# A change to a kernel

A Trainium2 kernel in Tile. Each change is traced through the code before it is run; then its result is given, and at the end why.

## The inputs

From the reference program:

~~~python
kernel_name = 'mk_pixart_seq_d4_seqx_r8_29a4b3'
~~~

The reference program's inputs, by name, type and shape:

~~~text
x: float32 [128, 64, 128]
ctx_1024: float32 [128, 64, 128]
cond_1024: float32 [128, 128]
L0_xcond_Wq: float32 [128, 128]
L0_xcond_bq: float32 [128]
L0_xcond_Wkv: float32 [128, 256]
L0_xcond_bkv: float32 [256]
L0_xcond_Wp: float32 [128, 128]
L0_xcond_bp: float32 [128]
L0_xcond_Wss_q: float32 [128, 256]
L0_xcond_bss_q: float32 [256]
L0_xcond_Wss_kv: float32 [128, 256]
L0_xcond_bss_kv: float32 [256]
L1_xcond_W_mod: float32 [128, 768]
L1_xcond_b_mod: float32 [768]
L1_xcond_W_qkv: float32 [128, 384]
L1_xcond_b_qkv: float32 [384]
L1_xcond_W_proj: float32 [128, 128]
L1_xcond_b_proj: float32 [128]
L1_xcond_W_qc: float32 [128, 128]
L1_xcond_b_qc: float32 [128]
L1_xcond_W_kvc: float32 [128, 256]
L1_xcond_b_kvc: float32 [256]
L1_xcond_W_cproj: float32 [128, 128]
L1_xcond_b_cproj: float32 [128]
L1_xcond_W_mlp1: float32 [128, 512]
L1_xcond_b_mlp1: float32 [512]
L1_xcond_W_mlp2: float32 [512, 128]
L1_xcond_b_mlp2: float32 [128]
L2_xcond_w_ada: float32 [128, 1152]
L2_xcond_b_ada: float32 [1152]
L2_xcond_w_qkv: float32 [128, 384]
L2_xcond_b_qkv: float32 [384]
L2_xcond_w_so: float32 [128, 128]
L2_xcond_b_so: float32 [128]
L2_xcond_w_q: float32 [128, 128]
L2_xcond_b_q: float32 [128]
L2_xcond_w_kv: float32 [128, 256]
L2_xcond_b_kv: float32 [256]
L2_xcond_w_co: float32 [128, 128]
L2_xcond_b_co: float32 [128]
L2_xcond_w_m1: float32 [128, 1024]
L2_xcond_b_m1: float32 [1024]
L2_xcond_w_m2: float32 [512, 128]
L2_xcond_b_m2: float32 [128]
L3_xcond_adaln_w: float32 [128, 768]
L3_xcond_adaln_b: float32 [768]
L3_xcond_qkv_w: float32 [128, 384]
L3_xcond_qkv_b: float32 [384]
L3_xcond_sa_proj_w: float32 [128, 128]
L3_xcond_sa_proj_b: float32 [128]
L3_xcond_q_w: float32 [128, 128]
L3_xcond_q_b: float32 [128]
L3_xcond_kv_w: float32 [128, 256]
L3_xcond_kv_b: float32 [256]
L3_xcond_ca_proj_w: float32 [128, 128]
L3_xcond_ca_proj_b: float32 [128]
L3_xcond_fc1_w: float32 [128, 512]
L3_xcond_fc1_b: float32 [512]
L3_xcond_fc2_w: float32 [512, 128]
L3_xcond_fc2_b: float32 [128]
~~~

## The kernel

This version passes the check below. Parts that the changes do not touch are left out, as marked.

~~~python
import math
import random
from contextlib import ExitStack
import concourse.bass as bass
import concourse.tile as tile
from concourse import mybir
from concourse.masks import make_identity
from concourse._compat import with_exitstack
F32 = mybir.dt.float32
AF = mybir.ActivationFunctionType
ALU = mybir.AluOpType
AX = mybir.AxisListType
P = 128
B, S, D = 128, 64, 128
NH, HD = 16, 8
NG = 4
CB = 8
T = CB * S
NCHUNK = B // CB
NT = T // P
NPAIR = CB // 2
N_ATTN = 7
TOPK = 16
MLP = 512
LANES = 8
NJ = MLP // P
TRIES = 48
NSOME = 30
NQBD, NPROB, NVAL = 3, 8, 4
SCALE = 1.0 / math.sqrt(HD)
REC_HI, REC_LO = 2.0**64, 2.0**-100
GONE = -(2.0**126)
BIASES = [
# ... lines 34 to 43 left out
NBIAS = sum(n for _, n in BIASES)
CONDS = [
# ... lines 46 to 51 left out
WEIGHTS = [
# ... lines 53 to 63 left out
MIXED = {
# ... lines 65 to 68 left out
PLAIN = [
# ... lines 70 to 73 left out
GATES = [
# ... lines 75 to 82 left out
PE, DVE, ACT, POOL, SP = "PE", "DVE", "ACT", "POOL", "SP"
class Planned:
    def __init__(self, make, kind, turn):
        self.make, self.kind, self.turn = make, kind, turn
        self.real, self.writer, self.readers, self.ops, self.end = None, None, [], [], 0.0
        self.taken = False
    def __call__(self):
        if self.real is None:
            self.real = self.make()
        return self.real
class Operation:
    def __init__(self, engine, cost, latency, tiles, needs, give, bulk, table, small, within):
        self.engine, self.cost, self.latency = engine, cost, latency
        self.tiles, self.needs, self.give, self.bulk = tiles, needs, give, bulk
        self.table, self.small, self.within = table, small, within
        self.end, self.after = None, []
        self.missing = sum(d.end is None for d in needs)
        self.ready = 0.0
        for d in needs:
            d.after.append(self)
            if d.end is not None:
                self.ready = max(self.ready, d.end + (Plan.HOP if d.engine != engine else 0.0))
class Plan:
    SPARE = 4
    HOP = 150.0
    SWITCH = 1300.0
    IDLE = 1000.0
    SHAPE = 95.0
    BLOCK = 256
    FETCH = 3400.0
    def __init__(self, tc, slots, warm, seed):
        self.tc, self.last, self.warm, self.random = tc, {}, warm, random.Random(seed)
        self.size = slots
        self.free = {kind: [(0.0, k) for k in range(n)] for kind, n in slots.items()}
        self.made, self.next_turn = {}, {}
        self.engine_free = dict.fromkeys((PE, DVE, ACT, POOL, SP), 0.0)
        self.ops = None
        self.table = None
        self.small, self.blocks = 0, [(k, -self.FETCH) for k in range(0, self.BLOCK, 32)]
    def tile(self, make, kind, bufs=None):
        if kind not in self.free:
            self.free[kind] = [(0.0, k) for k in range(bufs)]
        turn = None
        if bufs is not None:
            turn = self.made.get(kind, 0)
            self.made[kind] = turn + 1
        return Planned(make, kind, turn)
    def kept(self, real):
        t = Planned(None, None, None)
        t.real, t.taken = real, True
        return t
    def op(self, engine, cost, outs, ins, give, latency=0.0, bulk=False, table=None, small=0, within=False):
        tiles = list(dict.fromkeys([*outs, *ins]))
        needs = {}
        for t in tiles:
            if t.writer is not None:
                needs[t.writer] = True
        for t in outs:
            needs.update(dict.fromkeys(t.readers))
        o = Operation(engine, cost * self.random.uniform(0.99, 1.01), latency, tiles, needs, give, bulk, table, small, within)
        for t in outs:
            t.writer, t.readers = o, []
        for t in ins:
            if t not in outs:
                t.readers.append(o)
        for t in tiles:
            t.ops.append(o)
        self.ops.append(o)
    def start(self, o, first=True):
        at = self.engine_free[o.engine]
        if o.table not in (None, self.table):
            at += self.SWITCH
        if o.engine == PE and bool(o.small) != bool(self.small):
            at += self.SHAPE
        at = max(at, o.ready)
        want = {}
        for t in o.tiles:
            if not t.taken:
                want.setdefault(t.kind, []).append(t)
        o.want = want
        if want:
            if o.engine == PE:
                seen = {o}
                for t in o.tiles:
                    if t.kind in self.PSUM and not t.taken and not all(self.led(p, seen, want) for p in t.ops):
                        return None
            for kind, tiles in want.items():
                if len(self.free[kind]) < len(tiles) + (0 if first or kind != "some" else self.SPARE):
                    return None
                if tiles[0].turn is not None:
                    first = self.next_turn.get(kind, 0)
                    if sorted(t.turn for t in tiles) != list(range(first, first + len(tiles))):
                        return None
            for t in o.tiles:
                if not t.taken:
                    at = max(at, sorted(self.free[t.kind])[want[t.kind].index(t)][0])
        if o.small:
            at += self.late(o, at)
        return at
    def late(self, o, at, keep=False):
        total = 0.0
        for k, (used, asked) in enumerate(self.blocks):
            waits, n = 0.0, o.small
            while used + n >= self.BLOCK:
                n -= self.BLOCK - used
                there = at + waits + o.cost * (1 - n / o.small)
                waits += max(0.0, asked + self.FETCH - there)
                used, asked = 0, max(there, asked + self.FETCH)
            total += waits
            if keep:
                self.blocks[k] = used + n, asked
        return total / len(self.blocks)
    PSUM = ("mm", "ps", "po")
    def led(self, p, seen, want):
        if p.end is not None or p in seen:
            return True
        if not all(self.led(d, seen, want) for d in p.needs):
            return False
        seen.add(p)
        for t in p.tiles:
            if not t.taken and t not in want.setdefault(t.kind, []):
                want[t.kind].append(t)
        return True
    def give_out(self, o, at):
        idle, fresh = at - self.engine_free[o.engine], None
        for t in [t for tiles in o.want.values() for t in tiles]:
            if not t.taken:
                t.taken = True
                slots = self.free[t.kind]
                empty, t.slot = min(slots)
                slots.remove(min(slots))
                if o.engine == PE and t.kind in self.PSUM:
                    idle, fresh = min(idle, at - empty), fresh or t
                if t.turn is not None:
                    self.next_turn[t.kind] = t.turn + 1
                if self.tc is not None:
                    t()
        if self.tc is not None:
            if fresh and idle > self.IDLE:
                self.in_turn(lambda: self.warm(fresh(), idle / 2))
            self.in_turn(o.give)
        self.table = o.table or self.table
        if o.engine == PE:
            self.small = o.small
            if o.small:
                self.late(o, at, True)
        self.engine_free[o.engine] = at + o.cost
        o.end = at + o.cost + o.latency
        for d in o.after:
            d.missing -= 1
            d.ready = max(d.ready, o.end + (self.HOP if d.engine != o.engine else 0.0))
        for t in o.tiles:
            t.end = max(t.end, o.end)
            if t.kind is not None and all(p.end is not None for p in t.ops):
                self.free[t.kind].append((t.end + self.HOP, t.slot))
    def in_turn(self, give):
        traced = self.tc.nc.cur_bb.bb.instructions
        n = len(traced)
        give()
        behind = mybir.DependencyInfo(mybir.DependencyClass.NoSync, mybir.DependencyReason.DATA)
        for i in self.tc.nc.cur_bb.bb.instructions[n:]:
            if i.engine in self.last:
                self.tc.add_manual_dep(i, self.last[i.engine], behind, reason="in turn")
            self.last[i.engine] = i.name
    WINDOW, AHEAD = 80, 40
    def run(self, lanes, count, ahead=()):
        todo = [[] for _ in lanes] + [[(count, o) for o in ahead]]
        chunk = 0
        while True:
            for n, write in enumerate(lanes):
                if len(todo[n]) <= self.AHEAD and chunk < count:
                    self.ops = []
                    write(chunk)
                    todo[n] += [(chunk, o) for o in self.ops]
                    chunk += 1
            best = None
            oldest = min((ops[0][0] for ops in todo if ops), default=None)
            for n, ops in enumerate(todo):
                for i, (c, o) in enumerate(ops[: self.WINDOW]):
                    if o.missing or best and max(o.ready, self.engine_free[o.engine]) > best[0][0]:
                        continue
                    at = self.start(o, c == oldest or o.within)
                    if at is not None and (best is None or (at, o.bulk, i, c) < best[0]):
                        best = (at, o.bulk, i, c), n, i, o
            if best is None:
                return math.inf if any(todo) else max(self.engine_free.values())
            (at, *_), n, i, o = best
            del todo[n][i]
            self.give_out(o, at)
@with_exitstack
def kernel_body(ctx: ExitStack, tc: tile.TileContext, ins: dict, out: bass.AP, nchunk: int = NCHUNK):
    nc = tc.nc
    const = ctx.enter_context(tc.tile_pool(name="const", bufs=1))
    ps_mm = ctx.enter_context(tc.tile_pool(name="ps_mm", bufs=3, space=bass.MemoryType.PSUM))
    ps_s = ctx.enter_context(tc.tile_pool(name="ps_s", bufs=2, space=bass.MemoryType.PSUM))
    ps_o = ctx.enter_context(tc.tile_pool(name="ps_o", bufs=1, space=bass.MemoryType.PSUM))
    def mm_tile(name):
        return ps_mm.tile([P, T], F32, tag="mm", name=name)
    def mixed(to, of):
        nc.vector.tensor_copy(
            to.rearrange("p (g d h) -> p g h d", g=NG, h=4), of.rearrange("p (g h d) -> p g h d", g=NG, h=4)
        )
    ident = const.tile([P, P], F32, name="ident")
    make_identity(nc, ident)
    ones = const.tile([P, P], F32, name="ones")
    nc.gpsimd.memset(ones, 1.0)
    minus_half = const.tile([P, NT], F32, name="minus_half")
    nc.gpsimd.memset(minus_half, -0.5)
    cond_in = const.tile([P, D], F32, name="cond_in")
    bias_in = const.tile([NBIAS, P], F32, name="bias_in")
    bias = const.tile([P, NBIAS], F32, name="bias")
    mixed_bias = const.tile([P, NBIAS], F32, name="mixed_bias")
    bm1h = const.tile([P, NJ], F32, name="bm1h")
    scT = const.tile([P, B], F32, name="scT")
    dram = ctx.enter_context(tc.tile_pool(name="dram", bufs=1, space=bass.MemoryType.DRAM))
    gates_dram = [dram.tile([B, 2, D], F32, name=f"gates{n}") for n in range(len(GATES))]
    mods, W, plain, col, at = {}, {}, {}, {}, 0
    for name, n in BIASES:
        col[name] = at
        at += n
    for key, _, _, kinds in CONDS:
        for i, kind in enumerate(kinds.split()):
            if kind in ("scale", "shift"):
                mods[key, i] = const.tile([P, B], F32, name=f"mod_{key}_{i}")
    for name, k, n in WEIGHTS:
        W[name] = const.tile([P, n] if k == 1 else [P, k, n], F32, name=f"w_{name}")
    for name, *_ in PLAIN:
        plain[name] = const.tile([P, D], F32, name=f"plain_{name}")
    def bvec(name, i=0):
        return bias[:, col[name] + i : col[name] + i + 1]
    def bmix(name):
        return mixed_bias[:, col[name] : col[name] + 1]
    def prepare(plan, pool, ready):
        plan.ops = []
        op = plan.op
        start = plan.kept(True)
        def scratch(width):
            t = plan.tile(lambda: pool[t.slot][:, :width], "some")
            return t
        def mm(name):
            return plan.tile(lambda: mm_tile(name), "mm")
        ci, bi, th, mb, ph, biases = plan.kept(True), plan.kept(True), scratch(D), scratch(P), mm("ph"), plan.kept(True)
        op(SP, 500, [ci], [], lambda: nc.sync.dma_start(out=cond_in, in_=ins["cond_1024"]), 2000)
        op(SP, 500, [bi], [], lambda: nc.sync.dma_start(out=bias_in, in_=ins["biases"]), 2000)
        op(DVE, 290, [mb], [bi], lambda: mixed(mb()[:NBIAS], bias_in))
        def turn_biases():
            nc.tensor.transpose(ph()[:, :NBIAS], bias_in, ident[:NBIAS, :NBIAS])
            nc.tensor.transpose(ph()[:, P : P + NBIAS], mb()[:NBIAS], ident[:NBIAS, :NBIAS])
        def keep_biases():
            nc.vector.tensor_copy(bias, ph()[:, :NBIAS])
            nc.vector.tensor_copy(mixed_bias, ph()[:, P : P + NBIAS])
            at = col["L2_xcond_b_m1"]
            nc.vector.tensor_scalar(bm1h, bias[:, at : at + NJ], 0.5, None, ALU.mult)
        op(PE, 400, [ph], [bi, mb], turn_biases)
        op(DVE, 600, [biases], [ph], keep_biases)
        pc = mm("pc")
        op(ACT, 320, [th], [ci], lambda: nc.scalar.activation(th(), cond_in, AF.Tanh, scale=0.5))
        def silu():
            nc.vector.scalar_tensor_tensor(th(), th(), 1.0, cond_in, ALU.add, ALU.mult)
            nc.vector.tensor_scalar_mul(th(), th(), 0.5)
        op(DVE, 520, [th], [th, ci], silu)
        op(PE, 220, [pc], [th], lambda: nc.tensor.transpose(pc()[:, :P], th(), ident))
        sc = plan.kept(True)
        op(DVE, 290, [sc], [pc], lambda: nc.vector.tensor_copy(scT, pc()[:, :P]))
        def spread_bias(p, bname, i, start):
            r = col[bname] + i
            nc.tensor.matmul(p, lhsT=ident[:NBIAS, r : r + 1].to_broadcast([NBIAS, P]), rhs=bias_in, start=start, stop=True)
        def added(p, w, b, bv):
            if w is not None:
                nc.tensor.matmul(p, lhsT=bvec(*bv).to_broadcast([P, P]), rhs=W[w], start=True, stop=False)
            spread_bias(p, b, 0, w is None)
        for layer in range(4):
            of, late = f"L{layer}", layer > 1
            dma, queue = (nc.sync, SP) if late else (nc.scalar, ACT)
            parts, weights = [], {}
            for key, wname, bname, kinds in CONDS:
                if not key.startswith(of):
                    continue
                kinds = kinds.split()
                for i0 in range(0, len(kinds), 4):
                    some = kinds[i0 : i0 + 4]
                    cw, p = scratch(len(some) * P), mm("pm")
                    cols = slice(i0 * P, (i0 + len(some)) * P)
                    op(queue, 450, [cw], [], lambda cw=cw, wname=wname, cols=cols: dma.dma_start(
                        out=cw(), in_=ins[wname][:, cols]
                    ), 3500, bulk=late)
                    those = [(i, kind) for i, kind in enumerate(some) if kind in ("scale", "shift")]
                    def products(p=p, cw=cw, those=those):
                        for i, _ in those:
                            nc.tensor.matmul(
                                p()[:, i * P : (i + 1) * P], lhsT=cw()[:, i * P : (i + 1) * P], rhs=scT, start=True, stop=True
                            )
                    def keep(p=p, those=those, key=key, i0=i0, bname=bname):
                        for i, kind in those:
                            b, one = bvec(bname, i0 + i), (1.0, ALU.add) if kind == "scale" else (None,)
                            nc.vector.tensor_scalar(mods[key, i0 + i], p()[:, i * P : (i + 1) * P], b, one[0], ALU.add, *one[1:])
                    done = plan.kept(True)
                    if those:
                        op(PE, 223 * len(those), [p], [cw, sc], products, bulk=late)
                        op(DVE, 350 * len(those), [done], [p, biases], keep, bulk=late)
                        parts.append(done)
                    weights[key, i0] = cw
            ready_w = {}
            for name, k, n in WEIGHTS:
                if not name.startswith(of):
                    continue
                m = MIXED.get(name, 0)
                ready_w[name] = whole = plan.kept(True)
                if m:
                    raw = scratch(m)
                    op(queue, 450, [raw], [], lambda raw=raw, name=name, m=m: dma.dma_start(
                        out=raw(), in_=ins[name][:, :m]
                    ), 3000, bulk=late)
                    def order(raw=raw, name=name, m=m):
                        for i in range(0, m, P):
                            mixed(W[name][:, i : i + P], raw()[:, i : i + P])
                    part = plan.kept(True)
                    op(DVE, 280 * m // P, [part], [raw], order, bulk=late)
                    parts.append(part)
                if m < n:
                    of_w, to = (ins[name][:, m:], W[name][:, m:]) if k == 1 else (
                        ins[name].rearrange("(k p) n -> p k n", p=P), W[name]
                    )
                    op(queue, 450, [whole], [], lambda of_w=of_w, to=to: dma.dma_start(out=to, in_=of_w), 3000, bulk=late)
                    parts.append(whole)
            for name, w, b, bv in PLAIN:
                if name.startswith(of):
                    p, done = mm("pb"), plan.kept(True)
                    op(PE, 450, [p], [ready_w[w], bi, biases], lambda p=p, w=w, b=b, bv=bv: added(p()[:, :D], w, b, bv), bulk=late)
                    op(ACT, 300, [done], [p], lambda p=p, name=name: nc.scalar.copy(plain[name], p()[:, :D]), bulk=late)
                    parts.append(done)
            for n, (key, i, w, b, bv) in enumerate(GATES):
                if key != of:
                    continue
                bname, kinds = next((bname, kinds.split()) for k, _, bname, kinds in CONDS if k == key)
                cw, g, p, done = weights[key, i - i % 4], scratch(2 * D), mm("pg"), plan.kept(True)
                def products(cw=cw, i=i, p=p, bname=bname, w=w, b=b, bv=bv):
                    nc.tensor.matmul(
                        p()[:, :D], lhsT=scT, rhs=cw()[:, i % 4 * P : (i % 4 + 1) * P], start=True, stop=False
                    )
                    spread_bias(p()[:, :D], bname, i, False)
                    added(p()[:, D : 2 * D], w, b, bv and bv)
                def keep(g=g, p=p, half=kinds[i] == "half"):
                    nc.vector.tensor_copy(g()[:, :D], p()[:, :D])
                    nc.vector.tensor_tensor(g()[:, D:], g()[:, :D], p()[:, D : 2 * D], ALU.mult)
                    if half:
                        nc.vector.tensor_scalar_mul(g()[:, :D], g()[:, :D], 0.5)
                op(PE, 900, [p], [cw, sc, bi, biases, *([ready_w[w]] if w else [])], products, bulk=late)
                op(DVE, 600, [g], [p], keep, bulk=late)
                op(SP, 400, [done], [g], lambda n=n, g=g: nc.sync.dma_start(
                    out=gates_dram[n].rearrange("b k d -> b (k d)"), in_=g()
                ), 2500, bulk=late)
                parts.append(done)
            op(SP, 1, [ready[layer]], parts, lambda: None)
        return plan.ops
    x_flat = ins["x"].rearrange("b s d -> (b s) d")
    c_flat = ins["ctx_1024"].rearrange("b s d -> (b s) d")
    o_flat = out.rearrange("b s d -> (b s) d")
    def by_batch(m, c):
        return m[:, c * CB : (c + 1) * CB].unsqueeze(2).to_broadcast([P, CB, S])
    def b3(t):
        return t.rearrange("p (b s) -> p b s", b=CB)
    HW = HD + 1
    def lane(n, plan, work, safe, acc, ready, vblocks, queries, pool):
        op, layer = plan.op, [0]
        def wop(engine, cost, outs, takes, *rest, **how):
            op(engine, cost, outs, [*takes, ready[layer[0]]], *rest, **how)
        def sb(shape, tag, bufs=1):
            name = f"{tag}{n}"
            return plan.tile(lambda: work.tile(shape, F32, tag=name, name=name, bufs=bufs), name, bufs)
        def mm(name):
            return plan.tile(lambda: mm_tile(name), "mm")
        def shared(shape, tag):
            return plan.tile(lambda: work.tile(shape, F32, tag=tag, name=tag, bufs=plan.size[tag]), tag)
        def some(shape):
            def make():
                a = pool[t.slot]
                return a.rearrange("p (a b) -> p a b", a=shape[1]) if len(shape) == 3 else (
                    a.rearrange("p (a b c) -> p a b c", a=shape[1], b=shape[2]) if len(shape) == 4 else a
                )
            t = plan.tile(make, "some")
            return t
        if not safe:
            sums = [plan.kept(a) for a in acc]
        def load(src, c, tag=None, behind=()):
            t = sb([P, NT, D], "x") if tag == "x" else some([P, NT, D])
            op(SP, 100, [t], behind, lambda: nc.sync.dma_start(
                out=t(), in_=src[c * T : (c + 1) * T, :].rearrange("(t p) d -> p t d", p=P)
            ), 4000)
            return t
        def flip(x, name):
            p = mm(name)
            def turn():
                for t in range(NT):
                    nc.tensor.transpose(p()[:, t * P : (t + 1) * P], x()[:, t, :], ident)
            op(PE, 460, [p], [x], turn)
            return p
        def moments(x):
            parts = sb([P, NT, 3], "parts")
            def stats():
                for t in range(0, NT, 2):
                    nc.vector.bn_stats(
                        parts()[:, t : t + 2, :].rearrange("p t k -> p (t k)"),
                        x()[:, t : t + 2, :].rearrange("p t d -> p d t"),
                    )
            op(DVE, 740, [parts], [x], stats)
            return parts
        def normal(x, mv, eps):
            rstd = sb([P, NT], "rstd", 2)
            op(DVE, 238, [rstd], [mv], lambda: nc.vector.tensor_scalar(
                rstd().unsqueeze(2), mv()[:, :, 2:3], 1.0 / D, eps, ALU.mult, ALU.add
            ))
            op(POOL, 1070, [rstd], [rstd], lambda: nc.gpsimd.tensor_tensor(rstd(), rstd(), minus_half, ALU.pow))
            xn = some([P, NT, D])
            def norm():
                for t in range(NT):
                    nc.vector.tensor_scalar(
                        xn()[:, t, :], x()[:, t, :], mv()[:, t, 1:2], rstd()[:, t : t + 1], ALU.subtract, ALU.mult
                    )
            op(DVE, 1480, [xn], [x, mv, rstd], norm)
            return flip(xn, "pn")
        def modulate(h, pn, scale, shift, c):
            wop(DVE, 690, [h], [pn], lambda: nc.vector.tensor_tensor(b3(h()), b3(pn()), by_batch(scale, c), ALU.mult))
            op(POOL, 1080, [h], [h], lambda: nc.gpsimd.tensor_tensor(b3(h()), b3(h()), by_batch(shift, c), ALU.add))
        def ln(x, eps, scale=None, shift=None, c=None):
            mv = moments(x)
            pn = normal(x, mv, eps)
            h = some([P, T])
            if scale is None:
                op(ACT, 585, [h], [pn], lambda: nc.scalar.copy(h(), pn()))
            else:
                modulate(h, pn, scale, shift, c)
            return h, mv
        def attention(hq, hkv, wq, bq, wk, wv, topk=False):
            taken = plan.kept(True)
            pk = mm("pk")
            wop(PE, 865, [pk], [hkv], lambda: nc.tensor.matmul(pk(), lhsT=wk, rhs=hkv(), start=True, stop=True))
            kT = some([P, T])
            op(ACT, 585, [kT], [pk], lambda: nc.scalar.copy(kT(), pk()))
            pq, qbd = mm("pq"), plan.tile(lambda: queries[qbd.slot], "qbd")
            wop(PE, 865, [pq, qbd, taken], [hq], lambda: nc.tensor.matmul(pq(), lhsT=wq, rhs=hq(), start=True, stop=True))
            qT = some([P, T])
            op(ACT, 590, [qT, qbd], [pq], lambda: nc.scalar.activation(qT(), pq(), AF.Identity, bias=bq))
            def spread():
                for j in range(4):
                    nc.sync.dma_start(out=qbd()[j::4, j, :], in_=qT()[j::4, :])
            op(SP, 2900, [qbd], [qT], spread, 2500)
            pv = mm("pv")
            vbuf = plan.tile(lambda: vblocks[vbuf.slot], "values")
            def values():
                for m in range(NPAIR):
                    cols = slice(m * P, (m + 1) * P)
                    nc.tensor.matmul(pv()[:, cols], lhsT=hkv()[:, cols], rhs=wv, start=True, stop=True)
            wop(PE, 900, [pv, vbuf], [hkv, taken], values)
            def keep():
                for b in range(2):
                    rows = slice(b * S, (b + 1) * S)
                    nc.scalar.copy(
                        vbuf()[rows, :, :, b, 0:HD],
                        pv()[rows].rearrange("p (m h d) -> p m h d", m=NPAIR, d=HD),
                    )
            op(ACT, 1200, [vbuf], [pv], keep)
            on = some([P, 2, 2, D])
            recs = sb([P, 2, NH, 2], "rec", 2)
            if topk and not safe:
                counts = sb([P, 8], "counts")
            def probs():
                return [shared([P, 2, 2, 4, S], "prob") for _ in range(2)]
            def weigh(quad):
                pscs = [plan.tile(lambda: ps_s.tile([P, 2, 2, 4 * S], F32, tag="ps", name="ps"), "ps") for _ in range(2)]
                def scores():
                    for u in range(2):
                        for b in range(2):
                            for g in range(NG):
                                bb = quad * 4 + u * 2 + b
                                rows, cols = slice(32 * g, 32 * g + 32), slice(bb * S, (bb + 1) * S)
                                nc.tensor.matmul(
                                    pscs[g // 2]()[b * S : (b + 1) * S, g % 2, u].rearrange("p (h q) -> p h q", h=4),
                                    lhsT=kT()[rows, cols],
                                    rhs=qbd()[rows, :, cols],
                                    start=True,
                                    stop=True,
                                )
                prs = probs()
                op(PE, 1050, [*pscs, *prs, taken], [kT, qbd], scores, small=64)
                for psc, pr in zip(pscs, prs):
                    op(ACT, 1020, [pr], [psc], lambda pr=pr, psc=psc: nc.scalar.activation(
# ... lines 570 to 573 left out
            def weigh_rows(i, prs):
                quad, gp = divmod(i, 2)
                psc = plan.tile(lambda: ps_s.tile([P, 2, 2, 2, 2, S], F32, tag="ps", name="ps"), "ps")
                def scores():
                    for u in range(2):
                        for k in range(2):
                            for b in range(2):
                                for e in range(2):
                                    for gi in range(2):
                                        g, bb = 2 * gp + gi, quad * 4 + u * 2 + b
                                        rows, cols = slice(32 * g, 32 * g + 32), slice(bb * S, (bb + 1) * S)
                                        nc.tensor.matmul(
                                            psc()[e * S : (e + 1) * S, gi, u, k, b],
                                            lhsT=qbd()[rows, 2 * k + e, cols],
                                            rhs=kT()[rows, cols],
                                            start=True,
                                            stop=True,
                                        )
                pr = prs[gp]
                op(PE, 1088, [psc] if gp else [psc, *prs, taken], [kT, qbd], scores, small=128, within=gp > 0)
                exs = []
                for half in range(2):
                    ex = some([P, 8, S])
                    def s8(half=half):
                        return psc().rearrange("p g u k b s -> p (g u k b) s")[:, 8 * half : 8 * half + 8]
# ... lines 599 to 613 left out
                            def take(ex=ex, w=w, m1=m1, m2=m2, j0=j0):
                                rows = range(j0, j0 + 2)
                                for j in rows:
                                    nc.vector.max(m1()[:, j, :], ex()[:, j, :])
                                for j in rows:
                                    nc.vector.match_replace(w()[:, j, :], m1()[:, j, :], ex()[:, j, :], GONE)
                                for j in rows:
                                    nc.vector.max(m2()[:, j, :], w()[:, j, :])
                                for j in rows if safe else ():
                                    nc.vector.match_replace(w()[:, j, :], m2()[:, j, :], w()[:, j, :], GONE)
# ... lines 624 to 650 left out
                    def turn(ppt=ppt, ex=ex):
                        for k in range(4):
                            nc.tensor.transpose(
                                ppt()[:, k * P : (k + 1) * P],
                                ex()[:, 2 * k : 2 * k + 2, :].rearrange("p b s -> p (b s)"), ident,
                            )
                    op(PE, 460, [ppt], [ex], turn)
                    def back(ppt=ppt, half=half):
                        pr8 = pr().rearrange("p g u (k e) q -> p (g u k) (e q)", e=2)
                        nc.scalar.copy(pr8[:, 4 * half : 4 * half + 4], ppt().rearrange("p (k q) -> p k q", k=4))
                    op(ACT, 600, [pr], [ppt], back)
            def gather(quad, prs):
                po = plan.tile(lambda: ps_o.tile([P, NH, 2, HW], F32, tag="po", name="po"), "po")
# ... lines 664 to 696 left out
                def watch():
                    r = recs().rearrange("p v h b -> p (v h b)")
                    nc.gpsimd.tensor_scalar(fits, r, REC_LO, None, ALU.is_ge)
                    nc.gpsimd.tensor_tensor(acc[0], acc[0], r, ALU.add)
                    nc.gpsimd.tensor_tensor(acc[1], acc[1], fits, ALU.add)
# ... lines 702 to 707 left out
            def turn():
                pot5 = pot().rearrange("p (v u b q) -> p v b u q", v=2, u=2, b=2)
                for quad in range(2):
                    for b in range(2):
                        nc.tensor.transpose(pot5[:, quad, b], on()[:, quad, b, :], ident)
# ... lines 713 to 715 left out
            return oT
        def by_token(n, part, c, behind):
            g = some([P, NT, D])
            def fetch():
                for e in range(2):
                    rows = gates_dram[n][c * CB + e : (c + 1) * CB : 2, part, :]
                    nc.sync.dma_start(
                        out=g()[e * S : (e + 1) * S], in_=rows.unsqueeze(0).to_broadcast([S, NT, D])
                    )
            wop(SP, 1300, [g], behind, fetch, 2500)
            return g
        def add(x, gate, c, parts):
            if isinstance(gate, str):
                wop(POOL, 1310, [x], [x], lambda: nc.gpsimd.tensor_tensor(
                    x(), x(), plain[gate].unsqueeze(1).to_broadcast([P, NT, D]), ALU.add
                ), bulk=True)
            else:
                g = by_token(gate, 1, c, [parts])
                op(POOL, 1310, [x], [x, g], lambda: nc.gpsimd.tensor_tensor(x(), x(), g(), ALU.add), bulk=True)
        def residual(py, x, gate, c, behind):
            if isinstance(gate, str):
                op(DVE, 690, [x], [x, py], lambda: nc.vector.tensor_tensor(x(), v3(py()), x(), ALU.add))
            else:
                g = by_token(gate, 0, c, [behind])
                y = some([P, NT, D])
                op(DVE, 690, [y], [py, g], lambda: nc.vector.tensor_tensor(y(), v3(py()), g(), ALU.mult))
                op(POOL, 1310, [x], [x, y], lambda: nc.gpsimd.tensor_tensor(x(), x(), y(), ALU.add))
        def v3(p):
            return p.rearrange("p (t d) -> p t d", t=NT)
        def project(oT, w, x, gate, c):
            py = mm("py")
            def product():
                for t in range(NT):
                    cols = slice(t * P, (t + 1) * P)
                    nc.tensor.matmul(py()[:, cols], lhsT=oT()[:, cols], rhs=w, start=True, stop=True)
            wop(PE, 900, [py], [oT], product)
            residual(py, x, gate, c, oT.behind)
        def mlp_out(gs, w2, x, gate, c):
            py = mm("py")
            def sum_up():
                for t in range(NT):
                    cols = slice(t * P, (t + 1) * P)
                    for j in range(NJ):
                        nc.tensor.matmul(
                            py()[:, cols], lhsT=gs[j // 2]()[:, j % 2, cols], rhs=w2[:, j, :], start=(j == 0), stop=(j == NJ - 1)
                        )
            wop(PE, 3570, [py], gs, sum_up)
            residual(py, x, gate, c, gs[1])
        def product(w, j, h, name, *takes):
            p = mm(name)
            wop(PE, 865, [p, *takes], [h], lambda: nc.tensor.matmul(
                p(), lhsT=w[:, j * P : (j + 1) * P], rhs=h(), start=True, stop=True
            ))
            return p
        def gelu_mlp(h, w1, b1, w2, x, gate, c):
            gs = [shared([P, NJ // 2, T], "prob") for _ in range(2)]
            def part(j):
                ph = product(w1, j, h, "ph", *([] if j else gs))
                op(ACT, 690, [gs[j // 2]], [ph], lambda: nc.scalar.activation(
                    gs[j // 2]()[:, j % 2, :], ph(), AF.Gelu_apprx_tanh, bias=bvec(b1, j)
                ), table="gelu")
            for j in range(NJ):
                part(j)
            mlp_out(gs, w2, x, gate, c)
        def swiglu_mlp(h, w1, b1, w2, x, gate, c):
            gs = [shared([P, NJ // 2, T], "prob") for _ in range(2)]
            def part(j):
                pa = product(w1, j, h, "pa", *([] if j else gs))
                z, w = some([P, T]), some([P, T])
                op(ACT, 690, [z], [pa], lambda: nc.scalar.activation(z(), pa(), AF.Identity, bias=bvec(b1, j)))
                op(ACT, 690, [w], [pa], lambda: nc.scalar.activation(
                    w(), pa(), AF.Tanh, bias=bm1h[:, j : j + 1], scale=0.5
                ))
                op(DVE, 740, [z], [w, z], lambda: nc.vector.scalar_tensor_tensor(z(), w(), 1.0, z(), ALU.add, ALU.mult))
                pg = product(w1, NJ + j, h, "pg")
                op(DVE, 740, [gs[j // 2]], [pg, z], lambda: nc.vector.scalar_tensor_tensor(
                    gs[j // 2]()[:, j % 2, :], pg(), bvec(b1, NJ + j), z(), ALU.add, ALU.mult
                ))
# ... lines 794 to 796 left out
        def chunk(c):
            def qkv(w, b):
                w = W[w]
                return w[:, 0:D], bmix(b), w[:, D : 2 * D], w[:, 2 * D : 3 * D]
            def q_kv(wq, bq, wkv):
                w = W[wkv]
                return W[wq], bmix(bq), w[:, 0:D], w[:, D : 2 * D]
            x = load(x_flat, c, "x")
            def scaled(key, scale, shift):
                return mods[key, scale], mods[key, shift], c
            def context(behind, eps=None, *scaled):
                ct, ck = load(c_flat, c, behind=behind), some([P, T])
                pn = flip(ct, "pc") if eps is None else normal(ct, moments(ct), eps)
                if scaled:
                    modulate(ck, pn, *scaled)
                else:
                    op(ACT, 585, [ck], [pn], lambda: nc.scalar.copy(ck(), pn()))
                return ck
            layer[0] = 0
            ck = context((), 1e-5, *scaled("L0kv", 0, 1))
            h, mv = ln(x, 1e-5, *scaled("L0q", 0, 1))
            add(x, "L0", c, mv)
            o = attention(h, ck, *q_kv("L0_xcond_Wq", "L0_xcond_bq", "L0_xcond_Wkv"))
            project(o, W["L0_xcond_Wp"], x, "L0", c)
            layer[0] = 1
            h, mv = ln(x, 1e-6, *scaled("L1", 1, 0))
            add(x, 0, c, mv)
            o = attention(h, h, *qkv("L1_xcond_W_qkv", "L1_xcond_b_qkv"))
            project(o, W["L1_xcond_W_proj"], x, 0, c)
            ck = context([o.behind], 1e-6)
            h, mv = ln(x, 1e-6)
            add(x, "L1c", c, mv)
# ... lines 829 to 831 left out
            add(x, 1, c, mv)
            gelu_mlp(h, W["L1_xcond_W_mlp1"], "L1_xcond_b_mlp1", W["L1_xcond_W_mlp2"], x, 1, c)
            layer[0] = 2
            h, mv = ln(x, 1e-6, *scaled("L2", 1, 0))
            add(x, 2, c, mv)
            o = attention(h, h, *qkv("L2_xcond_w_qkv", "L2_xcond_b_qkv"))
            project(o, W["L2_xcond_w_so"], x, 2, c)
            ck = context([o.behind])
            h, mv = ln(x, 1e-6, *scaled("L2", 4, 3))
            add(x, 3, c, mv)
# ... lines 842 to 847 left out
            swiglu_mlp(h, W["L2_xcond_w_m1"], "L2_xcond_b_m1", W["L2_xcond_w_m2"], x, 4, c)
            layer[0] = 3
            h, mv = ln(x, 1e-6, *scaled("L3", 1, 0))
            add(x, 5, c, mv)
            o = attention(h, h, *qkv("L3_xcond_qkv_w", "L3_xcond_qkv_b"))
            project(o, W["L3_xcond_sa_proj_w"], x, 5, c)
            ck = context([o.behind])
            h, mv = ln(x, 1e-6)
            add(x, "L3c", c, mv)
            o = attention(h, ck, *q_kv("L3_xcond_q_w", "L3_xcond_q_b", "L3_xcond_kv_w"))
            project(o, W["L3_xcond_ca_proj_w"], x, "L3c", c)
            h, mv = ln(x, 1e-6, *scaled("L3", 4, 3))
            add(x, 6, c, mv)
            gelu_mlp(h, W["L3_xcond_fc1_w"], "L3_xcond_fc1_b", W["L3_xcond_fc2_w"], x, 6, c)
            op(SP, 100, [], [x], lambda: nc.sync.dma_start(
                out=o_flat[c * T : (c + 1) * T, :].rearrange("(t p) d -> p t d", p=P), in_=x()
            ), 4000)
        return chunk
    def network(lanes, safe, acc=None):
        def warm(tile, ns):
            axes = " ".join("abcde"[: len(tile.shape) - 1])
            flat = tile.rearrange(f"p {axes} -> p ({axes})")
            columns = int(ns / 1.7)
            while columns > 0:
                n = min(columns, flat.shape[1], 512)
                nc.tensor.matmul(flat[:, :n], lhsT=ident, rhs=W["L1_xcond_W_mlp1"][:, :n], start=True, stop=True)
                columns -= n
        slots = {"mm": 3, "ps": 2, "po": 1, "qbd": 1 if safe else NQBD, "prob": 2 if safe else NPROB,
                 "values": 1 if safe else NVAL, "some": 10 if safe else NSOME}
        def planned(seed, tc=None, work=None, *tiles):
            plan = Plan(tc, slots, warm, seed)
            tiles, ready = tiles or (None, None, None), [plan.kept(True) for _ in range(4)]
            ahead = () if safe else prepare(plan, tiles[-1], ready)
            plan.engine_free[POOL] = 0.0 if safe else 10000.0
            return plan.run([lane(n, plan, work, safe, acc, ready, *tiles) for n in range(min(lanes, nchunk))], nchunk, ahead)
        seed = 0 if safe else min(range(TRIES), key=planned)
        with tc.tile_pool(name=f"work{int(safe)}", bufs=1) as work:
            vblocks = []
            for k in range(slots["values"]):
                v = work.tile([P, NPAIR, NH, 2, HW], F32, tag=f"vbuf{k}", name=f"vbuf{k}", bufs=1)
                nc.gpsimd.memset(v, 0.0)
                for b in range(2):
                    nc.gpsimd.memset(v[b * S : (b + 1) * S, :, :, b, HD : HD + 1], 1.0)
                vblocks.append(v)
            queries = []
            for k in range(slots["qbd"]):
                q = work.tile([P, 4, T], F32, tag=f"qbd{k}", name=f"qbd{k}", bufs=1)
                nc.gpsimd.memset(q, 0.0)
                queries.append(q)
            pool = [work.tile([P, T], F32, tag=f"some{k}", name=f"some{k}", bufs=1) for k in range(slots["some"])]
            assert planned(seed, tc, work, vblocks, queries, pool) < math.inf
    acc = [const.tile([P, m], F32, name=k) for k, m in (("recsum", 4 * NH), ("fitting", 4 * NH), ("taken", 8))]
    fits = const.tile([P, 4 * NH], F32, name="fits")
    for a in acc:
        nc.gpsimd.memset(a, 0.0)
    network(LANES, False, acc)
    ok = const.tile([P, 8 * NH + 8], F32, name="ok")
    nc.vector.tensor_scalar(ok[:, 0 : 4 * NH], acc[0], REC_HI, None, ALU.is_le)
    nc.vector.tensor_scalar(ok[:, 4 * NH : 8 * NH], acc[1], float(N_ATTN * nchunk), None, ALU.is_equal)
    nc.vector.tensor_scalar(ok[:, 8 * NH :], acc[2], float(8 * TOPK * nchunk), None, ALU.is_equal)
    ok1 = const.tile([P, 1], F32, name="ok1")
    nc.vector.tensor_reduce(ok1, ok, AX.X, ALU.min)
    pok = mm_tile("pok")
    nc.tensor.matmul(pok[0:1, 0:1], lhsT=ok1, rhs=ones[:, 0:1], start=True, stop=True)
    n_ok = const.tile([1, 1], mybir.dt.int32, name="n_ok")
    nc.vector.tensor_copy(n_ok, pok[0:1, 0:1])
# ... lines 914 to 916 left out
def kernel(**inputs):
# ... lines 918 to 927 left out
    for name, a in host.items():
        a = _np.ascontiguousarray(a)
        arrays[f"in_{name}_dram"] = a
        args[name] = nc.dram_tensor(
            f"in_{name}_dram", a.shape, _mybir.dt.from_np(a.dtype), kind="ExternalInput"
        ).ap()
    out = nc.dram_tensor("out_0_dram", (B, S, D), F32, kind="ExternalOutput").ap()
# ... lines 935 to 939 left out
~~~

## The check

Each version is built for the chip and then run in the instruction-level simulator with its race detector on. The run must end, and the outputs must be finite and agree with the reference within bounds. A version can fail by a data race, a semaphore race, a deadlock, NaN or inf, wrong values, a read of memory that it has not written, or a refusal by the build. The simulator fills memory that was never written with NaN and refuses most reads of bytes that still belong to an earlier tile. Tile gives a tile its slot at its first write; tiles of one tag take their slots in the order in which the code first writes them, while other ready work may be reordered; a deadlock over slots is found when the kernel is built.

## Change 1, to the kernel above

~~~diff
--- before.py
+++ after.py
@@ -246,7 +246,7 @@
             self.last[i.engine] = i.name
     WINDOW, AHEAD = 80, 40
     def run(self, lanes, count, ahead=()):
-        todo = [[] for _ in lanes] + [[(count, o) for o in ahead]]
+        todo = [[] for _ in lanes] + [[(-1, o) for o in ahead]]
         chunk = 0
         while True:
             for n, write in enumerate(lanes):
@@ -256,14 +256,14 @@
                     todo[n] += [(chunk, o) for o in self.ops]
                     chunk += 1
             best = None
-            oldest = min((ops[0][0] for ops in todo if ops), default=None)
+            oldest = min((ops[0][0] for ops in todo[: len(lanes)] if ops), default=None)
             for n, ops in enumerate(todo):
                 for i, (c, o) in enumerate(ops[: self.WINDOW]):
                     if o.missing or best and max(o.ready, self.engine_free[o.engine]) > best[0][0]:
                         continue
                     at = self.start(o, c == oldest or o.within)
-                    if at is not None and (best is None or (at, o.bulk, i, c) < best[0]):
-                        best = (at, o.bulk, i, c), n, i, o
+                    if at is not None and (best is None or (at, o.bulk, c >= 0, i, c) < best[0]):
+                        best = (at, o.bulk, c >= 0, i, c), n, i, o
             if best is None:
                 return math.inf if any(todo) else max(self.engine_free.values())
             (at, *_), n, i, o = best
@@ -312,10 +312,22 @@
         return bias[:, col[name] + i : col[name] + i + 1]
     def bmix(name):
         return mixed_bias[:, col[name] : col[name] + 1]
-    def prepare(plan, pool, ready):
+    def prepare(plan, ready, all_of_it, vblocks, queries, pool):
         plan.ops = []
         op = plan.op
-        start = plan.kept(True)
+        def clear(kind, cost, give):
+            t = plan.tile(lambda: None, kind)
+            op(POOL, cost, [t], [], lambda: give(t.slot))
+            return t
+        def clear_values(k):
+            nc.gpsimd.memset(vblocks[k], 0.0)
+            for b in range(2):
+                nc.gpsimd.memset(vblocks[k][b * S : (b + 1) * S, :, :, b, HD : HD + 1], 1.0)
+        cleared = [clear("qbd", 1800, lambda k: nc.gpsimd.memset(queries[k], 0.0)) for _ in range(plan.size["qbd"])]
+        cleared += [clear("values", 1500, clear_values) for _ in range(plan.size["values"])]
+        if not all_of_it:
+            op(SP, 1, ready, cleared, lambda: None)
+            return plan.ops
         def scratch(width):
             t = plan.tile(lambda: pool[t.slot][:, :width], "some")
             return t
@@ -354,7 +366,7 @@
         for layer in range(4):
             of, late = f"L{layer}", layer > 1
             dma, queue = (nc.sync, SP) if late else (nc.scalar, ACT)
-            parts, weights = [], {}
+            parts, weights, behind = cleared if layer == 0 else [], {}, [ready[layer - 2]] if late else []
             for key, wname, bname, kinds in CONDS:
                 if not key.startswith(of):
                     continue
@@ -363,7 +375,7 @@
                     some = kinds[i0 : i0 + 4]
                     cw, p = scratch(len(some) * P), mm("pm")
                     cols = slice(i0 * P, (i0 + len(some)) * P)
-                    op(queue, 450, [cw], [], lambda cw=cw, wname=wname, cols=cols: dma.dma_start(
+                    op(queue, 450, [cw], behind, lambda cw=cw, wname=wname, cols=cols: dma.dma_start(
                         out=cw(), in_=ins[wname][:, cols]
                     ), 3500, bulk=late)
                     those = [(i, kind) for i, kind in enumerate(some) if kind in ("scale", "shift")]
@@ -390,7 +402,7 @@
                 ready_w[name] = whole = plan.kept(True)
                 if m:
                     raw = scratch(m)
-                    op(queue, 450, [raw], [], lambda raw=raw, name=name, m=m: dma.dma_start(
+                    op(queue, 450, [raw], behind, lambda raw=raw, name=name, m=m: dma.dma_start(
                         out=raw(), in_=ins[name][:, :m]
                     ), 3000, bulk=late)
                     def order(raw=raw, name=name, m=m):
@@ -403,7 +415,7 @@
                     of_w, to = (ins[name][:, m:], W[name][:, m:]) if k == 1 else (
                         ins[name].rearrange("(k p) n -> p k n", p=P), W[name]
                     )
-                    op(queue, 450, [whole], [], lambda of_w=of_w, to=to: dma.dma_start(out=to, in_=of_w), 3000, bulk=late)
+                    op(queue, 450, [whole], behind, lambda of_w=of_w, to=to: dma.dma_start(out=to, in_=of_w), 3000, bulk=late)
                     parts.append(whole)
             for name, w, b, bv in PLAIN:
                 if name.startswith(of):
@@ -421,7 +433,7 @@
                         p()[:, :D], lhsT=scT, rhs=cw()[:, i % 4 * P : (i % 4 + 1) * P], start=True, stop=False
                     )
                     spread_bias(p()[:, :D], bname, i, False)
-                    added(p()[:, D : 2 * D], w, b, bv and bv)
+                    added(p()[:, D : 2 * D], w, b, bv)
                 def keep(g=g, p=p, half=kinds[i] == "half"):
                     nc.vector.tensor_copy(g()[:, :D], p()[:, :D])
                     nc.vector.tensor_tensor(g()[:, D:], g()[:, :D], p()[:, D : 2 * D], ALU.mult)
@@ -466,7 +478,7 @@
             sums = [plan.kept(a) for a in acc]
         def load(src, c, tag=None, behind=()):
             t = sb([P, NT, D], "x") if tag == "x" else some([P, NT, D])
-            op(SP, 100, [t], behind, lambda: nc.sync.dma_start(
+            op(SP, 900, [t], behind, lambda: nc.sync.dma_start(
                 out=t(), in_=src[c * T : (c + 1) * T, :].rearrange("(t p) d -> p t d", p=P)
             ), 4000)
             return t
@@ -877,22 +889,17 @@
         def planned(seed, tc=None, work=None, *tiles):
             plan = Plan(tc, slots, warm, seed)
             tiles, ready = tiles or (None, None, None), [plan.kept(True) for _ in range(4)]
-            ahead = () if safe else prepare(plan, tiles[-1], ready)
-            plan.engine_free[POOL] = 0.0 if safe else 10000.0
+            ahead = prepare(plan, ready, not safe, *tiles)
             return plan.run([lane(n, plan, work, safe, acc, ready, *tiles) for n in range(min(lanes, nchunk))], nchunk, ahead)
         seed = 0 if safe else min(range(TRIES), key=planned)
         with tc.tile_pool(name=f"work{int(safe)}", bufs=1) as work:
             vblocks = []
             for k in range(slots["values"]):
                 v = work.tile([P, NPAIR, NH, 2, HW], F32, tag=f"vbuf{k}", name=f"vbuf{k}", bufs=1)
-                nc.gpsimd.memset(v, 0.0)
-                for b in range(2):
-                    nc.gpsimd.memset(v[b * S : (b + 1) * S, :, :, b, HD : HD + 1], 1.0)
                 vblocks.append(v)
             queries = []
             for k in range(slots["qbd"]):
                 q = work.tile([P, 4, T], F32, tag=f"qbd{k}", name=f"qbd{k}", bufs=1)
-                nc.gpsimd.memset(q, 0.0)
                 queries.append(q)
             pool = [work.tile([P, T], F32, tag=f"some{k}", name=f"some{k}", bufs=1) for k in range(slots["some"])]
             assert planned(seed, tc, work, vblocks, queries, pool) < math.inf
~~~

### Trace

1. The diff, hunk by hunk.
 - `run`: prepare operations carry chunk -1; `oldest` looks at lanes only; the tie key gains `c >= 0`, so prepare wins ties.
 - `prepare`: new signature; POOL memsets of `queries[k]` and `vblocks[k]` become planned operations on kinds "qbd" and "values"; there is an early return for the safe network.
 - Layer loop: `parts` starts as `cleared` for layer 0; late DMAs take `ready[layer - 2]`.
 - `bv and bv` becomes `bv`.
 - `load` costs 900 on SP instead of 100.
 - `planned`: always calls `prepare`; the POOL start of 10000 and the direct memsets go.

2. Arguments. `prepare(plan, ready, not safe, *tiles)` gets `vblocks, queries, pool` in the order of `planned(seed, tc, work, vblocks, queries, pool)`. In dry runs the three are None, but `give_out` calls `o.give` only under `if self.tc is not None`. The removed `start` in `prepare` had no reader; `spread_bias` has its own parameter. This closes.

3. Does each buffer get cleared exactly once? "qbd" has slots 0, 1, 2. Each `clear` takes `min(slots)`. A slot returns only when `all(p.end is not None for p in t.ops)`, and `t.ops` also holds the operation that writes `ready[0]`, because `cleared` is its input list. So the three clears take 0, 1, 2 and the four value clears take 0 to 3. In the safe network there is one of each, with `op(SP, 1, ready, cleared, ...)` as last reader. `t` is local to each call of `clear`, so `give(t.slot)` sees its own slot.

4. Can a lane use a query or value buffer before its memset? `pq` and `pv` are taken through `wop`, which adds `ready[layer[0]]`. In layer 0 that is `ready[0]`, whose writer waits for all clears; `prepare` runs before any lane writes a chunk. The memset is therefore emitted before the partial DMA and the ACT copy into the same tile, and Tile orders them. This closes.

5. `ready[layer - 2]` for layers 2 and 3 is `ready[0]` and `ready[1]`, both written earlier in the same loop. No cycle. `cleared if layer == 0 else []` parses as the first tuple member only. `bv and bv` equals `bv`.

6. Slot starvation: prepare now never has `first` true, so "some" needs 4 spare. Previously its chunk was `count`, also never oldest while lanes remained, and lanes cannot finish before `ready[3]`. PSUM remains guarded by `led`, whose walk through `ready[0]` counts the "mm" tiles still to come. No stall is shown.

7. The plan order itself has changed, so what depends on order without being declared? `give_out` calls `self.warm(fresh(), idle / 2)` when a PE operation takes a PSUM tile after more than 1000 of idling. `warm` issues `nc.tensor.matmul(flat[:, :n], lhsT=ident, rhs=W["L1_xcond_W_mlp1"][:, :n], ...)`. That read of `W` is in no operation's `needs`. The question is whether the DMA into this weight is emitted before the first warm.

8. Order before the change. At equal time the key was `(at, bulk, i, c)`, and prepare had c = 16, the largest. Eight x loads and eight context loads at 100 each went first on SP, so `cond_in` started at 1600 and `bias_in` at 2100, ending near 4600. On DVE, the `mixed` of the biases (290) then tied at i = 0 with each lane's context statistics (740) and `rstd` (238), and lost. Eight lanes make 8 x 978 = 7824 from about 4250, so `mixed` ran near 12000 and the first PE operation, `turn_biases`, soon after. ACT had by then room for about 26 DMAs of 450. The weight could have been emitted.

9. Order after the change. Prepare wins ties. `cond_in` starts at 0 and `bias_in` at 500, ending at 1000 + 2000 = 3000. Lane loads start at 1000, and the first lands at 1000 + 900 + 4000 = 5900, so DVE has no lane work. `mixed` runs at 3150, ends at 3440, and `turn_biases` can start at 3590. PE `engine_free` is 0 and the "mm" slot's `empty` is 0, so `idle` is 3590, above `IDLE`. `led` admits it: `ph` has only `turn_biases` and `keep_biases`, which need nothing else. The warm is emitted just before it, with int(1795 / 1.7) = 1055 columns: pieces of 512, 512 and 31.

10. Which ACT DMAs are emitted by 3590? They start at 0, 450, 900, 1350, 1800, 2250; Tanh is ready at 2650, runs at 2700 with smaller i, ends at 3020; further DMAs start at 3020 and 3470. That makes eight. Jitter of one percent moves none of this far, so all 48 seeds agree.

11. Where does `L1_xcond_W_mlp1` stand in that queue? WEIGHTS, CONDS and MIXED are left out, so only uses bound it. Layer 0 comes first: conditions `L0kv` and `L0q` are two DMAs, `Wq`, `Wkv`, `Wp` at least three. Then the `L1` conditions, at least one DMA and two if more than four kinds. Then layer 1 weights, which include qkv, proj, the cross weights and mlp1. If key columns are reordered like query columns, `Wkv` and `W_qkv` take two DMAs each. In the order of use, mlp1 is about the sixteenth, near 7000. It would be in the first eight only if listed at the head of layer 1.

12. Correction to the possibility of blocking: "some" could let whole-weight DMAs overtake only when fewer than about five slots are free. With 30 slots, `th`, `mb` and a handful of `cw` and `raw`, and lane contexts starting only after 1000 at 900 apiece, no such shortage arises by 3590.

13. Consequence: the warm matmul reads `W["L1_xcond_W_mlp1"]` when no instruction has yet written it. Tile can order a read after an earlier emitted write, not after a later one. Its product lands in `ph` and is overwritten by the transposes, so outputs would not show it; the read itself is the fault.

14. Weighing. The buffer clearing, readiness and safe path close. The remaining fault is the undeclared weight read in `warm`, moved forward from about 12000 to about 3590 in the plan. It depends on the hidden table order only to a small degree and is the same on every seed. The forecast is a read of memory never written, met at the first PE operation.

Verdict before the run: it reads memory that it has not written, or goes out of bounds (chance of passing: 14 in 100).

### Result

The version read memory that it had not written, or went out of bounds.

~~~text
RuntimeError: Attempt to read data for sbuf tensor w_L1_xcond_W_mlp1_117 (id: 41) accessed memory that's uninitialized
~~~

## Trying a fix

Steps 7 and 13 already found it: `w_L1_xcond_W_mlp1_117` in the message is the `rhs` of the matmul in `warm`, read before its DMA was emitted. The filler needs an operand written before any plan; `ones` is one, 128 columns wide, so pieces shrink to `P`.

~~~diff
--- before.py
+++ after.py
@@ -882,6 +882,6 @@
             columns = int(ns / 1.7)
             while columns > 0:
-                n = min(columns, flat.shape[1], 512)
-                nc.tensor.matmul(flat[:, :n], lhsT=ident, rhs=W["L1_xcond_W_mlp1"][:, :n], start=True, stop=True)
+                n = min(columns, flat.shape[1], P)
+                nc.tensor.matmul(flat[:, :n], lhsT=ident, rhs=ones[:, :n], start=True, stop=True)
                 columns -= n
         slots = {"mm": 3, "ps": 2, "po": 1, "qbd": 1 if safe else NQBD, "prob": 2 if safe else NPROB,
~~~

Both operands of the filler matmul, `ident` and `ones`, are written on every path before `network` is called, so no planned order can put the read first. The plan itself and the SBUF total stay the same. The first filler becomes nine pieces instead of three, all in a tile that later matmuls overwrite. The remaining risk is a second undeclared order that this fault hid; the declared inputs of the printed operations show none. Chance of passing: 88 in 100.

The patched version passed the check.

The run confirms that with `ones` no read in the simulated run meets unwritten memory. It does not show a chip's result, since none was run. The patch cures the fault for the check and keeps all of change 1; it gives up the 512-column pieces. Declaring the weight as a need of a warmed operation would be another place. One correction to the forecast, "a tile that later matmuls overwrite": the transposes of `turn_biases` write only `:NBIAS` and `P : P + NBIAS`.

## Why change 1 failed

The deciding rule comes from the code and the message: Tile orders conflicting accesses as they are emitted, and a read emitted before the first write to its bytes reads unwritten memory. In the original kernel the same line stood, protected only by the planned order, in which `mixed` lost the DVE ties while the ACT DMAs went out. On a chip the product would do no harm, since the transposes overwrite every column that `keep_biases` reads.

On a chip. Only the checker objects to this; by the code and the pages no harm to the result on a chip follows (not run).

The trace in hindsight. Steps 7, 9 and 10 decided it, and their numbers recount. Step 8 is false in "from about 4250" and "`mixed` ran near 12000": the first context load ends at 4200, so statistics start at 4350. Lane 7's statistics end at 11936, where `norm` of lane 0, ready at 11220, also wins the tie. With its 1480 and lane 7's 238, `mixed` starts no earlier than 13654, which only strengthens the contrast. Step 14 repeats the 12000. Step 13 says too much in "is overwritten by the transposes": only the columns that `keep_biases` reads are overwritten, and the rest of the product stays in `ph` unread. Step 11's "about the sixteenth" was a guess over the left-out WEIGHTS, CONDS and MIXED. The message settles only that the weight was unwritten, not its place in the queue. That the first warm matmul is the one refused remains likely. The pass of the patched version, which leaves the plan as it was, bears out steps 3 to 6, whose orders close.

To carry over. When a change alters planned order or costs, look for instructions emitted outside the declared operations, such as a warm-up matmul, and check that every operand they read is written before the earliest moment they can now be emitted.
